# Output-bias add on VectorE and the first shared-expert gate/up unit on TensorE moved earlier in the projection and routing block

A Trainium2 kernel in raw Bass, reviewed for correctness before it was run.

## The reference

~~~python
import numpy as np
import jax
import jax.numpy as jnp
def _softmax(x, axis=-1):
    return jax.nn.softmax(x, axis=axis)
def _gelu(x):
    return jax.nn.gelu(x, approximate=True)
def _silu(x):
    return jax.nn.silu(x)
def _sigmoid(x):
    return jax.nn.sigmoid(x)
def _layernorm(x, axis=-1, eps=1e-05):
    m = jnp.mean(x, axis=axis, keepdims=True)
    v = jnp.var(x, axis=axis, keepdims=True)
    return (x - m) / jnp.sqrt(v + eps)
def _scatter_add(tgt, idx, src, axis=0):
    return tgt.at[idx].add(src)
def _segment_sum(src, seg, n):
    return jax.ops.segment_sum(src, seg, n)
kernel_name = 'mk_prb_d1_jaxref_r4_c44b06'
def setup_inputs(seed: int=0):
    np.random.seed(seed)
    _w = jnp.asarray
    def _L0_attn_setup():
        import jax, jax.numpy as jnp
        import numpy as np
        B, T, D = (4, 512, 256)
        H, Dh = (16, 64)
        key = jax.random.key(seed)
        ks = jax.random.split(key, 5)
        std_qkv = float(np.sqrt(2.0 / (Dh * D)))
        std_o = float(np.sqrt(2.0 / (D * Dh)))
        return {'x': jax.random.normal(ks[0], (B, T, D), dtype=jnp.float32), 'W_Q': jax.random.normal(ks[1], (H, Dh, D), dtype=jnp.float32) * std_qkv, 'b_Q': jnp.zeros((H, Dh), dtype=jnp.float32), 'W_K': jax.random.normal(ks[2], (H, Dh, D), dtype=jnp.float32) * std_qkv, 'b_K': jnp.zeros((H, Dh), dtype=jnp.float32), 'W_V': jax.random.normal(ks[3], (H, Dh, D), dtype=jnp.float32) * std_qkv, 'b_V': jnp.zeros((H, Dh), dtype=jnp.float32), 'W_O': jax.random.normal(ks[4], (H, D, Dh), dtype=jnp.float32) * std_o, 'b_O': jnp.zeros((D,), dtype=jnp.float32)}
    _L0_attn_in = _L0_attn_setup()
    def _L0_ffn_setup():
        import jax, jax.numpy as jnp
        import numpy as np
        E, K, H, I, SI = (32, 8, 256, 128, 512)
        CAP = 512
        LIMIT = 7.0
        SCALE = 2.5
        B, S = (2, 512)
        key = jax.random.key(seed)
        ks = jax.random.split(key, 8)
        s = 0.02
        return {'hidden_states': jax.random.normal(ks[0], (B, S, H), jnp.float32), 'router_weight': jax.random.normal(ks[1], (E, H), jnp.float32) * s, 'e_score_correction_bias': jnp.zeros((E,), jnp.float32), 'gate_up_proj': jax.random.normal(ks[2], (E, 2 * I, H), jnp.float32) * s, 'down_proj': jax.random.normal(ks[3], (E, H, I), jnp.float32) * s, 'shared_gate': jax.random.normal(ks[4], (SI, H), jnp.float32) * s, 'shared_up': jax.random.normal(ks[5], (SI, H), jnp.float32) * s, 'shared_down': jax.random.normal(ks[6], (H, SI), jnp.float32) * s}
    _L0_ffn_in = _L0_ffn_setup()
    _d = {'L0_attn_x': _L0_attn_in['x'], 'L0_attn_W_Q': _L0_attn_in['W_Q'], 'L0_attn_b_Q': _L0_attn_in['b_Q'], 'L0_attn_W_K': _L0_attn_in['W_K'], 'L0_attn_b_K': _L0_attn_in['b_K'], 'L0_attn_W_V': _L0_attn_in['W_V'], 'L0_attn_b_V': _L0_attn_in['b_V'], 'L0_attn_W_O': _L0_attn_in['W_O'], 'L0_attn_b_O': _L0_attn_in['b_O'], 'L0_ffn_router_weight': _L0_ffn_in['router_weight'], 'L0_ffn_e_score_correction_bias': _L0_ffn_in['e_score_correction_bias'], 'L0_ffn_gate_up_proj': _L0_ffn_in['gate_up_proj'], 'L0_ffn_down_proj': _L0_ffn_in['down_proj'], 'L0_ffn_shared_gate': _L0_ffn_in['shared_gate'], 'L0_ffn_shared_up': _L0_ffn_in['shared_up'], 'L0_ffn_shared_down': _L0_ffn_in['shared_down']}
    _x0 = _d['L0_attn_x']
    _d['L0_attn_x'] = jax.random.normal(jax.random.fold_in(jax.random.key(seed), 1), (2, 2048, 256), dtype=_x0.dtype)
    del _x0
    return _d
def reference(L0_attn_x, L0_attn_W_Q, L0_attn_b_Q, L0_attn_W_K, L0_attn_b_K, L0_attn_W_V, L0_attn_b_V, L0_attn_W_O, L0_attn_b_O, L0_ffn_router_weight, L0_ffn_e_score_correction_bias, L0_ffn_gate_up_proj, L0_ffn_down_proj, L0_ffn_shared_gate, L0_ffn_shared_up, L0_ffn_shared_down):
    def _L0_attn_ref(x, W_Q, b_Q, W_K, b_K, W_V, b_V, W_O, b_O):
        import jax, jax.numpy as jnp
        import numpy as np
        B, T, D = (4, 512, 256)
        H, Dh = (16, 64)
        Q = jnp.einsum('btd,hkd->bthk', x, W_Q) + b_Q
        K = jnp.einsum('btd,hkd->bthk', x, W_K) + b_K
        V = jnp.einsum('btd,hkd->bthk', x, W_V) + b_V
        d_head = W_Q.shape[1]
        scores = jnp.einsum('bqhk,bshk->bhqs', Q, K) / jnp.sqrt(jnp.asarray(d_head, x.dtype))
        attn = jax.nn.softmax(scores, axis=-1)
        out_h = jnp.einsum('bhqs,bshk->bqhk', attn, V)
        return jnp.einsum('bqhk,hdk->bqd', out_h, W_O) + b_O
    def _L0_ffn_ref(hidden_states, router_weight, e_score_correction_bias, gate_up_proj, down_proj, shared_gate, shared_up, shared_down):
        import jax, jax.numpy as jnp
        import numpy as np
        E, K, H, I, SI = (32, 8, 256, 128, 512)
        CAP = 512
        LIMIT = 7.0
        SCALE = 2.5
        B, S = (2, 512)
        b, s, _ = hidden_states.shape
        T = b * s
        x = hidden_states.reshape(T, H)
        logits = x.astype(jnp.float32) @ router_weight.astype(jnp.float32).T
        scores = jax.nn.sigmoid(logits)
        _, idx = jax.lax.top_k(scores + e_score_correction_bias, K)
        w = jnp.take_along_axis(scores, idx, axis=1)
        w = w / (w.sum(-1, keepdims=True) + 1e-20) * SCALE
        e_flat = idx.reshape(-1)
        onehot = jax.nn.one_hot(e_flat, E, dtype=jnp.int32)
        pos = jnp.cumsum(onehot, axis=0) - onehot
        pos = jnp.take_along_axis(pos, e_flat[:, None], axis=1)[:, 0]
        keep = pos < CAP
        slot = jnp.where(keep, e_flat * CAP + pos, E * CAP)
        tok = jnp.arange(T * K) // K
        buf = jnp.zeros((E * CAP + 1, H), x.dtype).at[slot].set(x[tok])
        xe = buf[:E * CAP].reshape(E, CAP, H)
        gu = jnp.einsum('ech,eoh->eco', xe, gate_up_proj)
        g, u = (gu[..., :I], gu[..., I:])
        g = jnp.minimum(g, LIMIT)
        u = jnp.clip(u, -LIMIT, LIMIT)
        h = jax.nn.silu(g) * u
        ye = jnp.einsum('eci,ehi->ech', h, down_proj)
        yp = ye.reshape(E * CAP, H)[jnp.minimum(slot, E * CAP - 1)]
        yp = jnp.where(keep[:, None], yp, 0.0) * w.reshape(-1)[:, None]
        routed = jax.ops.segment_sum(yp, tok, num_segments=T).reshape(b, s, H)
        shared = jax.nn.silu(hidden_states @ shared_gate.T) * (hidden_states @ shared_up.T) @ shared_down.T
        return routed + shared
    x = L0_attn_x
    xn = _layernorm(x, axis=-1)
    x = x + _L0_attn_ref(xn, L0_attn_W_Q, L0_attn_b_Q, L0_attn_W_K, L0_attn_b_K, L0_attn_W_V, L0_attn_b_V, L0_attn_W_O, L0_attn_b_O) + _L0_ffn_ref(xn, L0_ffn_router_weight, L0_ffn_e_score_correction_bias, L0_ffn_gate_up_proj, L0_ffn_down_proj, L0_ffn_shared_gate, L0_ffn_shared_up, L0_ffn_shared_down)
    return x
_drawn_inputs = setup_inputs
def setup_inputs(seed=0):
    import zlib
    import numpy as np
    out = dict(_drawn_inputs(seed))
    spreads = {'L0_attn_b_Q': (0.0, 2.0),
     'L0_attn_b_K': (0.0, 2.0),
     'L0_attn_b_V': (0.0, 2.0),
     'L0_attn_b_O': (0.0, 1.339),
     'L0_ffn_e_score_correction_bias': (0.0, 0.8)}
    factors = {'L0_attn_W_Q': 42.611,
     'L0_attn_W_K': 34.998,
     'L0_attn_W_V': 36.1,
     'L0_ffn_router_weight': 8.0,
     'L0_ffn_gate_up_proj': 8.0,
     'L0_ffn_down_proj': 8.0,
     'L0_ffn_shared_gate': 8.0,
     'L0_ffn_shared_up': 8.0,
     'L0_ffn_shared_down': 8.0}
    for name, (base, spread) in spreads.items():
        noise = np.random.default_rng([zlib.crc32(name.encode()), seed]).standard_normal(out[name].shape)
        drawn = base * np.exp(spread * noise) if base else spread * noise
        out[name] = jnp.asarray(drawn.astype(out[name].dtype))
    for name, factor in factors.items():
        out[name] = (out[name] * factor).astype(out[name].dtype)
    return out
~~~

## The kernel before

This version passed the check below.

Parts that the change does not touch are left out, as marked.

~~~python
from contextlib import ExitStack
import concourse.bass as bass
from concourse import mybir
F32 = mybir.dt.float32
F32R = mybir.dt.float32r
BF16 = mybir.dt.bfloat16
U32 = mybir.dt.uint32
ALU = mybir.AluOpType
ACT = mybir.ActivationFunctionType
AX = mybir.AxisListType
P = 128
B, T, D = 2, 2048, 256
TOK = B * T
NT = TOK // P
DK = D // P
H, DH = 16, 64
E, K = 32, 8
I, SI = 128, 512
CAP = 512
LIMIT, SCALE, EPS = 7.0, 2.5, 1e-5
CH = 512
NC = TOK // CH
TPC = CH // P
NS = T // P
SLOTS = E * CAP
# ... lines 26 to 34 left out
class Memory:
    def __init__(self, nc, stack, tag):
        self.nc, self.stack, self.tag = nc, stack, tag
    def sb(self, name, shape, dt=F32):
        return self.stack.enter_context(self.nc.sbuf_tensor(f"{self.tag}_{name}", shape, dt))
    def ps(self, name, shape, dt=F32):
        return self.stack.enter_context(self.nc.psum_tensor(f"{self.tag}_{name}", shape, dt))
    def sem(self, name):
        return self.stack.enter_context(self.nc.semaphore(f"{self.tag}_{name}"))
    def sems(self, name, n):
        return [self.sem(f"{name}{i}") for i in range(n)]
def project_and_route(nc, io, scr, keep, ahead):
    with ExitStack() as stack:
        m = Memory(nc, stack, "pr")
        ps = m.ps("ps", [P, 8, CH])
        x_sb = m.sb("x", [P, NT, D])
        xn = m.sb("xn", [P, NT, D])
        xnT = m.sb("xnT", [P, DK, TOK])
# ... lines 53 to 61 left out
        bv = m.sb("bv", [P, H * DH])
        bo = m.sb("bo", [P, D])
        eb = m.sb("eb", [P, E])
        stats = m.sb("stats", [P, NT, 6])
# ... lines 66 to 95 left out
        wr_loaded = m.sem("wr_loaded")
        weights_loaded = m.sem("weights_loaded")
        zero_made = m.sem("zero_made")
        zero_stored = m.sem("zero_stored")
# ... lines 100 to 136 left out
        XG = NT // 4
        ZR = SLOTS // P // 4
        N_WEIGHTS = 11
        ROUTED = 3
        ZEROS_FIRST = 10
        COUNTS_AT = 7
# ... lines 143 to 146 left out
        def _(sp):
            sp.dma_start(wr[:, :, :], io["wr"]).then_inc(wr_loaded, 16)
            for g in range(4):
                sp.dma_start(x_sb[:, g * XG:(g + 1) * XG, :],
                             io["x"][g * XG * P:(g + 1) * XG * P, :].rearrange("(t p) d -> p t d", p=P)
                             ).then_inc(x_loaded[g], 16)
            for dst, src in ((wq, io["wq"]), (wk, io["wk"]), (wv, io["wv"]), (wg, io["wg"]),
                             (wu, io["wu"]), (wd, io["wd"])):
                sp.dma_start(dst[:, :, :], src).then_inc(weights_loaded, 16)
            sp.dma_start(bq[:, :], io["bq"]).then_inc(weights_loaded, 16)
            sp.dma_start(bk[:, :], io["bk"]).then_inc(weights_loaded, 16)
            sp.dma_start(bv[:, :], io["bv"].partition_broadcast(P)).then_inc(weights_loaded, 16)
            sp.dma_start(bo[:, :], io["bo"].partition_broadcast(P)).then_inc(weights_loaded, 16)
            sp.dma_start(eb[:, :], io["eb"].partition_broadcast(P)).then_inc(weights_loaded, 16)
            sp.wait_ge(zero_made, 1)
            def zero_rows(g):
# ... lines 163 to 190 left out
                                 v_parts[n % 4].rearrange("p h a c -> p h (a c)").bitcast(F32)
                                 ).then_inc(v_stored[n % 4], 16)
            for q in range(2):
                sp.wait_ge(scattered[q], NT // 2 * K * 16)
            for e in range(2):
                load_expert(sp, io, scr, ahead, e, e)
            for n in range(4):
                sp.wait_ge(qk_stored[n], NC * H // 4 * 32)
            for n in range(4):
                sp.wait_ge(v_stored[n], 2 * NT // 4 * 16)
            sp.wait_ge(base_stored, NC * 16)
            sp.wait_ge(zero_stored, (ZR + 1) * 16)
        @block.gpsimd
        def _(pool):
            ident, n = keep["ident"], 0
            nc.gpsimd.memset(ident[:, :], 0.0)
            nc.gpsimd.memset(earlier[:, :], 1.0)
            nc.gpsimd.memset(onesb[:, :], 1.0)
            nc.gpsimd.memset(minus_half[:, :], -0.5).then_inc(pool_step, 1)
            pool.wait_ge(pool_step, 1)
            nc.gpsimd.affine_select(out=ident[:, :], in_=ident[:, :], compare_op=ALU.not_equal, fill=1.0,
                                    base=0, pattern=[[-1, P]], channel_multiplier=1)
            nc.gpsimd.affine_select(out=earlier[:, :], in_=earlier[:, :], compare_op=ALU.is_gt, fill=0.0,
                                    base=0, pattern=[[1, P]], channel_multiplier=-1)
            nc.gpsimd.iota(ebase[:, :, :], pattern=[[0, NT], [CAP, E]], base=1, channel_multiplier=0,
                           allow_small_or_imprecise_dtypes=True).then_inc(consts_made, 1)
            for g in range(4):
                tiles = slice(g * XG, (g + 1) * XG)
                wait_apart(pool, moments_done, g + 1, pool_waits)
                nc.gpsimd.tensor_scalar(veps[:, tiles], moments[:, tiles, 1], EPS, None, ALU.add
                                        ).then_inc(pool_step, 1)
                wait_apart(pool, pool_step, g + 2, pool_waits)
                nc.gpsimd.tensor_tensor(rstd[:, tiles], veps[:, tiles], minus_half[:, tiles], ALU.pow
                                        ).then_inc(rstd_done, 1)
            for c in range(ROUTED):
                for n, u, is_key, pair in qk_units(c):
                    pool.wait_ge(qk_sum, n + 1)
                    nc.gpsimd.tensor_tensor(part_lo[:, u % 4, :], qk_sums[:, u % 2, :],
                                            part_hi[:, u % 4, :].bitcast(F32), ALU.subtract).then_inc(qk_lo, 1)
            pool.wait_ge(index_done, 1)
            pool.wait_ge(zero_stored, (ZR + 1) * 16)
            def scatter(i):
                for q in range(2):
                    wait_apart(pool, scattered[q], i * (K * 16), pool_waits)
                    nc.gpsimd.tensor_copy(stage_i[:, q, :], keep["index"][:, bass.ds(2 * i + q, 1), :]
                                          .rearrange("p a k -> p (a k)"))
                    nc.gpsimd.tensor_copy(stage_x[:, q, :], xn[:, bass.ds(2 * i + q, 1), :]
                                          .rearrange("p a d -> p (a d)")).then_inc(staged, 1)
                    wait_apart(pool, staged, 2 * i + q + 1, pool_waits)
                    for k in range(K):
                        nc.gpsimd.indirect_dma_start(
                            out=scr["xbuf"][:, :],
                            out_offset=bass.IndirectOffsetOnAxis(ap=stage_i[:, q, k:k + 1], axis=0),
                            in_=stage_x[:, q, :], in_offset=None,
                            bounds_check=SLOTS - 1, oob_is_err=False).then_inc(scattered[q], 16)
            scatter(0)
            with pool.Fori(1, NT // 2) as i:
                scatter(i)
            for q in range(2):
                pool.wait_ge(scattered[q], NT // 2 * K * 16)
        @block.scalar
        def _(act):
            def sigmoid(c):
                act.wait_ge(logits_done, c + 1)
                wait_pos(act, scores_turned, c - 1)
                nc.scalar.activation(score_T[:, c % 2, :], ps[0:E, 6 + c % 2, :], ACT.Sigmoid
                                     ).then_inc(sigmoid_done, 1)
            for c in range(NC):
                for n in (2 * c, 2 * c + 1):
                    act.wait_ge(xt_ready, n + 1)
                    nc.scalar.copy(xnT[:, n % 2, c * CH:(c + 1) * CH], ps[:, n % 4, :]).then_inc(xnT_done, 1)
                if c:
                    sigmoid(c - 1)
            sigmoid(NC - 1)
            for half in range(2):
                act.wait_ge(scores_turned, (half + 1) * NC // 2)
                nc.scalar.copy(score[:, half * 16:half * 16 + 16, :],
                               ps[:, 4 + half, :].rearrange("p (t e) -> p t e", e=E)).then_inc(score_done, 1)
            def qk_high(c):
                for n, u, is_key, pair in qk_units(c):
                    bias = (bk if is_key else bq)[:, pair:pair + 1]
                    act.wait_ge(qk_ready, n + 1)
                    wait_pos(act, qk_stored[u % 4], (c * 4 + u // 4) * 32)
                    nc.scalar.activation(part_hi[:, u % 4, :], ps[:, 4 + u % 4, :], ACT.Identity, bias=bias
                                         ).then_inc(qk_hi, 1)
                    if isinstance(c, int):
                        wait_pos(act, qk_lo, n - 1)
                        nc.scalar.activation(qk_sums[:, u % 2, :], ps[:, 4 + u % 4, :], ACT.Identity, bias=bias
                                             ).then_inc(qk_sum, 1)
            for c in range(ROUTED):
                qk_high(c)
            with act.Fori(0, NC) as c:
                for u in range(4):
                    act.wait_ge(gu_ready, c * 4 + u + 1)
                    nc.scalar.activation(silu_g[:, u % 2, :], ps[:, 2 * (u % 2), :], ACT.Silu
                                         ).then_inc(silu_done, 1)
            with act.Fori(ROUTED, NC) as c:
                qk_high(c)
            for u in range(4):
                act.wait_ge(qk_stored[u], NC * H // 4 * 32)
            for n in range(2 * NT):
                act.wait_ge(v_summed, n + 1)
                wait_pos(act, v_stored[n % 4], (n // 4) * 16)
                nc.scalar.copy(v_parts[n % 4][:, :, 0, :],
                               v_sum[:, n % 2, :].rearrange("p (h c) -> p h c", c=DH)).then_inc(v_hi, 1)
        @block.vector
        def _(dve):
            nc.vector.memset(zeros, 0.0).then_inc(zero_made, 1)
            for g in range(4):
                tiles = range(g * XG, (g + 1) * XG)
                dve.wait_ge(x_loaded[g], 16)
                for t in tiles:
                    last = nc.vector.bn_stats(stats[:, t, :], x_sb[:, t, :])
                last.then_inc(stats_done, 1)
                dve.wait_ge(stats_done, g + 1)
                for t in tiles:
                    last = nc.vector.bn_aggr(moments[:, t, :], stats[:, t, :])
                last.then_inc(moments_done, 1)
                dve.wait_ge(moments_done, g + 1)
                dve.wait_ge(rstd_done, g + 1)
                for t in tiles:
                    last = nc.vector.tensor_scalar(xn[:, t, :], x_sb[:, t, :], moments[:, t, 0:1],
                                                   rstd[:, t:t + 1], ALU.subtract, ALU.mult)
                    if t % TPC == TPC - 1:
                        last.then_inc(xn_done, 1)
            steps = [0]
            def link(ins):
                steps[0] += 1
                ins.then_inc(route_step, 1)
                dve.wait_ge(route_step, steps[0])
            dve.wait_ge(score_done, 2)
            dve.wait_ge(weights_loaded, N_WEIGHTS * 16)
            link(nc.vector.tensor_tensor(key[:, :, :], score[:, :, :],
                                         eb[:, :].unsqueeze(1).to_broadcast([P, NT, E]), ALU.add))
            for t in range(NT):
                last = nc.vector.max(top[:, t, :], key[:, t, :])
            link(last)
            for t in range(NT):
                last = nc.vector.match_replace(ta[:, t, :], top[:, t, :], key[:, t, :], -3.0e38)
            link(last)
            nc.vector.tensor_tensor(maskb[:, :].rearrange("p (t e) -> p t e", e=E), ta[:, :, :], key[:, :, :],
                                    ALU.not_equal).then_inc(mask_done, 1)
            link(nc.vector.tensor_tensor(mask[:, :, :], ta[:, :, :], key[:, :, :], ALU.not_equal))
            link(nc.vector.tensor_tensor(weight[:, :, :], score[:, :, :], mask[:, :, :], ALU.mult))
            link(nc.vector.tensor_reduce(wsum[:, :], weight[:, :, :], AX.X, ALU.add))
            link(nc.vector.tensor_scalar(wsum[:, :], wsum[:, :], 1e-20, None, ALU.add))
            link(nc.vector.reciprocal(wsum[:, :], wsum[:, :]))
            link(nc.vector.tensor_tensor(weight[:, :, :], weight[:, :, :],
                                         wsum[:, :].unsqueeze(2).to_broadcast([P, NT, E]), ALU.mult))
            nc.vector.tensor_scalar(weight[:, :, :], weight[:, :, :], SCALE, None, ALU.mult)
            dve.wait_ge(counts_done, 1)
            counts = ps[:, 2:4, :].rearrange("p b (t e) -> p (b t) e", e=E)
            within = ps[:, 0:2, :].rearrange("p b (t e) -> p (b t) e", e=E)
            link(nc.vector.tensor_copy(ta[:, :, :], counts))
            a, b = ta, tb
            for s in (1, 2, 4, 8, 16):
                nc.vector.tensor_copy(b[:, 0:s, :], a[:, 0:s, :])
                link(nc.vector.tensor_tensor(b[:, s:NT, :], a[:, s:NT, :], a[:, 0:NT - s, :], ALU.add))
                a, b = b, a
            link(nc.vector.tensor_tensor(b[:, :, :], counts, a[:, :, :], ALU.subtract))
            nc.vector.tensor_tensor(a[:, :, :], within, b[:, :, :], ALU.subtract).then_inc(counts_read, 1)
            dve.wait_ge(counts_read, 1)
            link(nc.vector.scalar_tensor_tensor(out=b[:, :, :], in0=a[:, :, :], scalar=float(CAP),
                                                in1=mask[:, :, :], op0=ALU.is_lt, op1=ALU.mult))
            dve.wait_ge(consts_made, 1)
            link(nc.vector.tensor_tensor(a[:, :, :], a[:, :, :], ebase[:, :, :], ALU.add))
            link(nc.vector.tensor_tensor(key[:, :, :], a[:, :, :], b[:, :, :], ALU.mult))
            for t in range(NT):
                last = nc.vector.max(top[:, t, :], key[:, t, :])
            link(last)
            rows = ta[:, 0:K, :].rearrange("p k e -> p (k e)")
            flat = top[:, :, :].rearrange("p t k -> p (t k)")
            link(nc.vector.tensor_scalar(rows, flat, 0.0, float(SLOTS + 1), ALU.is_equal, ALU.mult))
            nc.vector.scalar_tensor_tensor(out=keep["index"][:, :, :].rearrange("p t k -> p (t k)"), in0=rows,
                                           scalar=-1.0, in1=flat, op0=ALU.add, op1=ALU.add
                                           ).then_inc(index_done, 1)
            dve.wait_ge(index_done, 1)
            for k in range(K):
                link(nc.vector.tensor_tensor(ta[:, :, :], key[:, :, :],
                                             top[:, :, k:k + 1].to_broadcast([P, NT, E]), ALU.is_equal))
                link(nc.vector.tensor_tensor(tb[:, :, :], ta[:, :, :], weight[:, :, :], ALU.mult))
                nc.vector.tensor_reduce(keep["gain"][:, :, k:k + 1], tb[:, :, :], AX.X, ALU.add)
            link(nc.vector.tensor_tensor(x_sb[:, :, :], x_sb[:, :, :],
                                         bo[:, :].unsqueeze(1).to_broadcast([P, NT, D]), ALU.add))
            def shared(c):
                for u in range(4):
                    dve.wait_ge(silu_done, c * 4 + u + 1)
                    if u == 0:
                        wait_pos(dve, down_ready, c)
                    nc.vector.tensor_tensor(hid[:, u, :], silu_g[:, u % 2, :], ps[:, 2 * (u % 2) + 1, :],
                                            ALU.mult).then_inc(hid_done, 1)
                dve.wait_ge(down_ready, c + 1)
                wait_pos(dve, base_stored, c * 16)
                for h in range(2):
                    last = nc.vector.tensor_tensor(base[:, 2 * h:2 * h + 2, :],
                                                   ps[:, 4 + h, :].rearrange("p (t d) -> p t d", d=D),
                                                   x_sb[:, bass.ds(c * TPC + 2 * h, 2), :], ALU.add)
                last.then_inc(base_done, 1)
            shared(0)
            with dve.Fori(1, NC) as c:
                shared(c)
            dve.wait_ge(qk_lo, ROUTED * H)
            with dve.Fori(ROUTED, NC) as c:
                for n, u, is_key, pair in qk_units(c):
                    bias = (bk if is_key else bq)[:, pair:pair + 1]
                    dve.wait_ge(qk_hi, n + 1)
                    nc.vector.scalar_tensor_tensor(out=part_lo[:, u % 4, :], in0=ps[:, 4 + u % 4, :], scalar=bias,
                                                   in1=part_hi[:, u % 4, :].bitcast(F32), op0=ALU.add,
                                                   op1=ALU.subtract).then_inc(qk_lo, 1)
            def v_low(n):
                dve.wait_ge(v_hi, n + 1)
                nc.vector.tensor_tensor(v_parts[n % 4][:, :, 1, :],
                                        v_sum[:, n % 2, :].rearrange("p (h c) -> p h c", c=DH),
                                        v_parts[n % 4][:, :, 0, :].bitcast(F32), ALU.subtract).then_inc(v_lo, 1)
            dve.wait_ge(zero_stored, (ZR + 1) * 16)
            for n in range(2 * NT):
                dve.wait_ge(v_ready, n + 1)
                wait_pos(dve, v_lo, n - 1)
                nc.vector.tensor_tensor(v_sum[:, n % 2, :], ps[:, n % 4, :],
                                        bv[:, (n % 2) * 512:(n % 2 + 1) * 512], ALU.add).then_inc(v_summed, 1)
                if n:
                    v_low(n - 1)
            v_low(2 * NT - 1)
        @block.tensor
        def _(pe):
            def logits(c):
                pe.wait_ge(xnT_done, 2 * c + 2)
                wait_pos(pe, sigmoid_done, c - 1)
                for k in range(DK):
                    last = nc.tensor.matmul(ps[0:E, 6 + c % 2, :], wr[:, k, :], xnT[:, k, c * CH:(c + 1) * CH],
                                            start=(k == 0), stop=(k == DK - 1))
                last.then_inc(logits_done, 1)
            def turn_scores(c):
                pe.wait_ge(sigmoid_done, c + 1)
                for t in range(c * TPC, (c + 1) * TPC):
                    last = nc.tensor.transpose(ps[:, 4 + t // 16, (t % 16) * E:(t % 16 + 1) * E],
                                               score_T[:, c % 2, t % TPC * P:(t % TPC + 1) * P],
                                               keep["ident"][0:E, 0:E])
                last.then_inc(scores_turned, 1)
            pe.wait_ge(consts_made, 1)
            for c in range(NC):
                pe.wait_ge(xn_done, c + 1)
                for k in range(DK):
                    n = 2 * c + k
                    wait_pos(pe, xnT_done, n - 3)
                    for j in range(TPC):
                        last = nc.tensor.transpose(ps[:, n % 4, j * P:(j + 1) * P],
                                                   xn[:, c * TPC + j, k * P:(k + 1) * P], keep["ident"][:, :])
                    last.then_inc(xt_ready, 1)
                if c == 0:
                    pe.wait_ge(wr_loaded, 16)
                if c:
                    logits(c - 1)
                if c > 1:
                    turn_scores(c - 2)
            logits(NC - 1)
            turn_scores(NC - 2)
            turn_scores(NC - 1)
            def counts():
                pe.wait_ge(mask_done, 1)
                for h in range(2):
                    nc.tensor.matmul(ps[:, h, :], earlier[:, :], maskb[:, h * 512:(h + 1) * 512],
                                     start=True, stop=True)
                    last = nc.tensor.matmul(ps[:, 2 + h, :], onesb[:, :], maskb[:, h * 512:(h + 1) * 512],
                                            start=True, stop=True)
                last.then_inc(counts_done, 1)
            pe.wait_ge(weights_loaded, N_WEIGHTS * 16)
            pe.wait_ge(score_done, 2)
            def qk(c):
                for n, u, is_key, pair in qk_units(c):
                    w = wk if is_key else wq
                    wait_pos(pe, qk_lo, n - 3)
                    for k in range(DK):
                        last = nc.tensor.matmul(ps[:, 4 + u % 4, :], w[:, k, pair * P:(pair + 1) * P],
                                                xnT[:, k, bass.ds(c * CH, CH)],
                                                start=(k == 0), stop=(k == DK - 1))
                    last.then_inc(qk_ready, 1)
                    if isinstance(c, int) and n == COUNTS_AT:
                        counts()
            def gate_up(c, u):
                wait_pos(pe, hid_done, c * 4 + u - 1)
                for bank, w in ((2 * (u % 2), wg), (2 * (u % 2) + 1, wu)):
                    for k in range(DK):
                        last = nc.tensor.matmul(ps[:, bank, :], w[:, k, u * P:(u + 1) * P],
                                                xnT[:, k, bass.ds(c * CH, CH)],
                                                start=(k == 0), stop=(k == DK - 1))
                last.then_inc(gu_ready, 1)
            def shared(c, following):
                for u in range(1, 4):
                    gate_up(c, u)
                if following:
                    gate_up(c + 1, 0)
                pe.wait_ge(hid_done, c * 4 + 4)
                wait_pos(pe, base_done, c)
                for j in range(TPC):
                    for u in range(4):
                        last = nc.tensor.matmul(ps[:, 4 + j // 2, (j % 2) * D:(j % 2 + 1) * D],
                                                hid[:, u, j * P:(j + 1) * P], wd[:, u, :],
                                                start=(u == 0), stop=(u == 3))
                last.then_inc(down_ready, 1)
            for c in range(ROUTED):
                qk(c)
            pe.wait_ge(counts_read, 1)
            pe.wait_ge(qk_lo, ROUTED * H)
            gate_up(0, 0)
            shared(0, True)
            with pe.Fori(1, NC - 1) as c:
                shared(c, True)
            shared(NC - 1, False)
            pe.wait_ge(base_done, NC)
            with pe.Fori(ROUTED, NC) as c:
                qk(c)
            for n in range(2 * NT):
                t, half = n // 2, n % 2
                wait_pos(pe, v_summed, n - 3)
                for k in range(DK):
                    last = nc.tensor.matmul(ps[:, n % 4, :], xnT[:, k, t * P:(t + 1) * P],
                                            wv[:, k, half * 512:(half + 1) * 512],
                                            start=(k == 0), stop=(k == DK - 1))
                last.then_inc(v_ready, 1)
def load_expert(sp, io, scr, ahead, e, q):
    sp.dma_start(ahead["xe"][:, q, :, :], scr["xbuf"][bass.ds(e * CAP, CAP), :]
                 .rearrange("(t p) d -> p t d", p=P)).then_inc(ahead["loaded"][q], 16)
    sp.dma_start(ahead["gu"][:, q, :, :], io["gu"][bass.ds(e, 1), :, :, :]
                 .rearrange("a p k o -> p (a k) o")).then_inc(ahead["loaded"][q], 16)
    sp.dma_start(ahead["dn"][:, q, :], io["dn"][bass.ds(e, 1), :, :]
                 .rearrange("a p d -> p (a d)")).then_inc(ahead["loaded"][q], 16)
def run_experts(nc, io, scr, keep, ahead):
    with ExitStack() as stack:
        m = Memory(nc, stack, "ex")
        ps = m.ps("ps", [P, 8, CH])
        CT = CAP // P
        xe, gu, dn, loaded = (ahead[name] for name in ("xe", "gu", "dn", "loaded"))
        xeT = m.sb("xeT", [P, 2, DK, CAP])
        gate = m.sb("gate", [P, 2, CAP])
        up = m.sb("up", [P, 2, CAP])
        silu_g = m.sb("silu_g", [P, 2, CAP])
        hid = m.sb("hid", [P, 2, CAP])
        dn_old = m.sb("dn_old", [P, 2, D])
        ye = m.sb("ye", [P, 2, CT, D])
        turned = m.sem("turned")
        xeT_done = m.sem("xeT_done")
        gu_ready = m.sem("gu_ready")
        gate_done = m.sem("gate_done")
        up_done = m.sem("up_done")
        silu_done = m.sem("silu_done")
        hid_done = m.sem("hid_done")
        dn_kept = m.sem("dn_kept")
        down_ready = m.sem("down_ready")
        ye_done = m.sem("ye_done")
        stored = m.sems("stored", 2)
        sp_waits, pool_waits = m.sem("sp_waits"), m.sem("pool_waits")
        block = stack.enter_context(nc.Block())
        @block.sync
        def _(sp):
            def load(i):
                for q in range(2):
                    e = 2 * i + q
                    wait_apart(sp, turned, 2 * i + q - 1, sp_waits)
                    wait_apart(sp, gu_ready, 2 * i + q - 1, sp_waits)
                    wait_apart(sp, dn_kept, 2 * i + q - 1, sp_waits)
                    load_expert(sp, io, scr, ahead, e, q)
            with sp.Fori(1, E // 2) as i:
                load(i)
        @block.gpsimd
        def _(pool):
            def store(i):
                for q in range(2):
                    e = 2 * i + q
                    wait_apart(pool, ye_done, 2 * i + q + 1, pool_waits)
                    pool.dma_start(scr["ye"][bass.ds(e * CAP, CAP), :].rearrange("(t p) d -> p t d", p=P),
                                   ye[:, q, :, :]).then_inc(stored[q], 16)
            with pool.Fori(0, E // 2) as i:
                store(i)
            for q in range(2):
                pool.wait_ge(stored[q], E // 2 * 16)
        @block.scalar
        def _(act):
            def turn(i, q):
                n = 2 * i + q
                act.wait_ge(turned, n + 1)
                nc.scalar.copy(xeT[:, q, :, :], ps[:, 0:2, :]).then_inc(xeT_done, 1)
            def down(i, q):
                n = 2 * i + q
                act.wait_ge(down_ready, n + 1)
                wait_pos(act, stored[q], i * 16)
                nc.scalar.copy(ye[:, q, :, :].rearrange("p t d -> p (t d)"),
                               ps[:, 2:4, :].rearrange("p b c -> p (b c)")).then_inc(ye_done, 1)
            def silu(i, q):
                n = 2 * i + q
                act.wait_ge(gate_done, n + 1)
                nc.scalar.activation(silu_g[:, q, :], gate[:, q, :], ACT.Silu).then_inc(silu_done, 1)
            for q in range(2):
                turn(0, q)
                silu(0, q)
            def both(i):
                for q in range(2):
                    turn(i, q)
                    down(i - 1, q)
                    silu(i, q)
            both(1)
            with act.Fori(2, E // 2) as i:
                both(i)
            for q in range(2):
                down(E // 2 - 1, q)
        @block.vector
        def _(dve):
            def hidden(i):
                for q in range(2):
                    n = 2 * i + q
                    dve.wait_ge(gu_ready, n + 1)
                    wait_pos(dve, down_ready, n - 1)
                    nc.vector.tensor_copy(dn_old[:, q, :], dn[:, q, :]).then_inc(dn_kept, 1)
                    nc.vector.tensor_scalar(gate[:, q, :], ps[:, 4 + 2 * q, :], LIMIT, None, ALU.min
                                            ).then_inc(gate_done, 1)
                    nc.vector.tensor_scalar(up[:, q, :], ps[:, 5 + 2 * q, :], LIMIT, -LIMIT, ALU.min, ALU.max
                                            ).then_inc(up_done, 1)
                    dve.wait_ge(up_done, n + 1)
                    dve.wait_ge(silu_done, n + 1)
                    nc.vector.tensor_tensor(hid[:, q, :], silu_g[:, q, :], up[:, q, :], ALU.mult
                                            ).then_inc(hid_done, 1)
            hidden(0)
            with dve.Fori(1, E // 2) as i:
                hidden(i)
        @block.tensor
        def _(pe):
            def turn(i, q):
                pe.wait_ge(loaded[q], i * 48 + 48)
                wait_pos(pe, xeT_done, 2 * i + q)
                for k in range(DK):
                    for t in range(CT):
                        last = nc.tensor.transpose(ps[:, k, t * P:(t + 1) * P],
                                                   xe[:, q, t, k * P:(k + 1) * P], keep["ident"][:, :])
                last.then_inc(turned, 1)
            def gate_up(i, q):
                n = 2 * i + q
                pe.wait_ge(xeT_done, n + 1)
# ... lines 628 to 642 left out
            for q in range(2):
                turn(0, q)
                gate_up(0, q)
            def both(i):
                for q in range(2):
                    turn(i, q)
                    down(i - 1, q)
                    gate_up(i, q)
            both(1)
            with pe.Fori(2, E // 2) as i:
# ... lines 653 to 655 left out
GT = 4
TILES = T // P
GROUPS = TILES // GT
PV_LAG = GT + 1
OUT_LAG = 2 * GT + 1
LAST = OUT_LAG + TILES
BANK = (4, 5, 7, 7)
FREED = (4, 4, 3, 1)
OUT_BANK = 4
BACK = (1, 1, 1, 2)
def attend(nc, io, scr, keep):
    with ExitStack() as stack:
# ... lines 668 to 795 left out
        def _(pool):
# ... lines 797 to 801 left out
            with pool.Fori(0, NT) as n:
# ... lines 803 to 809 left out
                for r in range(2):
# ... lines 811 to 815 left out
                    for k in range(4):
                        nc.gpsimd.tensor_scalar(rows[:, k, :], rows[:, k, :], g_gain[:, 4 * r + k:4 * r + k + 1],
                                                None, ALU.mult).then_inc(g_step, 1)
                        wait_apart(pool, g_step, n * (2 * K) + 8 * r + 2 * k + 1, pool_waits)
                        nc.gpsimd.tensor_tensor(rest[:, :], rest[:, :], rows[:, k, :], ALU.add).then_inc(g_step, 1)
                        wait_apart(pool, g_step, n * (2 * K) + 8 * r + 2 * k + 2, pool_waits)
                pool.dma_start(scr["rest"][:, bass.ds(n, 1), :].rearrange("p a d -> p (a d)"), rest[:, :]
# ... lines 823 to 937 left out
        def _(dve):
# ... lines 939 to 956 left out
            def body(b, h, s):
# ... lines 958 to 970 left out
                if s["out"]:
# ... lines 972 to 981 left out
                    nc.vector.scalar_tensor_tensor(out=acc[:, t, :], in0=ps[:, OUT_BANK, 0:D], scalar=inv[:, t:t + 1],
                                                   in1=acc[:, t, :], op0=ALU.mult, op1=ALU.add
                                                   ).then_inc(added, 1)
                    if isinstance(head, int) and (head - behind + 1) == H:
                        dve.wait_ge(rest_loaded[t % 2], 16 * (t // 2 + 1))
                        dve.wait_ge(added, n + 1)
                        nc.vector.tensor_tensor(acc[:, t, :], acc[:, t, :], rest_t[:, t % 2, :], ALU.add
                                                ).then_inc(finished, 1)
                if s["pv"] and s["pv"][2] == 0:
# ... lines 991 to 993 left out
                    dve.wait_ge(exp_done, 2 * GT * (group + 1))
                    nc.vector.tensor_tensor(total[:, tiles], half_sum[:, tiles, 0], half_sum[:, tiles, 1], ALU.add
                                            ).then_inc(sum_step, 1)
                    dve.wait_ge(sum_step, group + 1)
                    nc.vector.reciprocal(inv[:, tiles], total[:, tiles]).then_inc(inv_done, 1)
            over_heads(dve, body)
def build(nc, io):
    scr = {
        "xbuf": nc.dram_tensor("xbuf", (SLOTS, D), F32, kind="Internal").ap(),
        "ye": nc.dram_tensor("ye", (SLOTS + P, D), F32, kind="Internal").ap(),
        "q": nc.dram_tensor("q_parts", (2, H * DH, TOK), F32, kind="Internal").ap(),
        "k": nc.dram_tensor("k_parts", (2, H * DH, TOK), F32, kind="Internal").ap(),
        "v": nc.dram_tensor("v_parts", (H, P, NT, P), F32, kind="Internal").ap(),
        "base": nc.dram_tensor("base", (P, NT, D), F32, kind="Internal").ap(),
        "rest": nc.dram_tensor("rest", (P, NT, D), F32, kind="Internal").ap(),
# ... lines 1009 to 1027 left out
def kernel(**inputs):
# ... lines 1029 to 1036 left out
    laid = {
# ... lines 1038 to 1043 left out
        "bv": a["L0_attn_b_V"].reshape(H * DH),
        "bo": a["L0_attn_b_O"],
        "wo": np.concatenate([wo, wo], axis=1),
        "wr": halves(a["L0_ffn_router_weight"]),
# ... lines 1048 to 1056 left out
    for name, v in laid.items():
        v = np.ascontiguousarray(v)
        arrays[f"in_{name}"] = v
        io[name] = nc.dram_tensor(f"in_{name}", v.shape, mybir.dt.from_np(v.dtype), kind="ExternalInput").ap()
    io["out"] = nc.dram_tensor("out", (TOK, D), F32, kind="ExternalOutput").ap()
# ... lines 1062 to 1065 left out
~~~

## The change

The change fills idle time at the front of the projection and routing phase. VectorE adds the attention output bias to the residual `x_sb` while TensorE and ScalarE are still producing router scores, instead of after routing, just before the shared expert needs it. TensorE issues the first gate/up unit of the shared expert as soon as the routing counts have left PSUM banks 0 to 3, without waiting for the last low halves of the Q/K split. The arithmetic and the number of semaphore increments stay the same.

~~~diff
--- before.py
+++ after.py
@@ -317,10 +317,12 @@
             def link(ins):
                 steps[0] += 1
                 ins.then_inc(route_step, 1)
                 dve.wait_ge(route_step, steps[0])
+            dve.wait_ge(weights_loaded, N_WEIGHTS * 16)
+            link(nc.vector.tensor_tensor(x_sb[:, :, :], x_sb[:, :, :],
+                                         bo[:, :].unsqueeze(1).to_broadcast([P, NT, D]), ALU.add))
             dve.wait_ge(score_done, 2)
-            dve.wait_ge(weights_loaded, N_WEIGHTS * 16)
             link(nc.vector.tensor_tensor(key[:, :, :], score[:, :, :],
                                          eb[:, :].unsqueeze(1).to_broadcast([P, NT, E]), ALU.add))
             for t in range(NT):
                 last = nc.vector.max(top[:, t, :], key[:, t, :])
@@ -369,10 +371,8 @@
                 link(nc.vector.tensor_tensor(ta[:, :, :], key[:, :, :],
                                              top[:, :, k:k + 1].to_broadcast([P, NT, E]), ALU.is_equal))
                 link(nc.vector.tensor_tensor(tb[:, :, :], ta[:, :, :], weight[:, :, :], ALU.mult))
                 nc.vector.tensor_reduce(keep["gain"][:, :, k:k + 1], tb[:, :, :], AX.X, ALU.add)
-            link(nc.vector.tensor_tensor(x_sb[:, :, :], x_sb[:, :, :],
-                                         bo[:, :].unsqueeze(1).to_broadcast([P, NT, D]), ALU.add))
             def shared(c):
                 for u in range(4):
                     dve.wait_ge(silu_done, c * 4 + u + 1)
                     if u == 0:
@@ -490,10 +490,10 @@
                 last.then_inc(down_ready, 1)
             for c in range(ROUTED):
                 qk(c)
             pe.wait_ge(counts_read, 1)
+            gate_up(0, 0)
             pe.wait_ge(qk_lo, ROUTED * H)
-            gate_up(0, 0)
             shared(0, True)
             with pe.Fori(1, NC - 1) as c:
                 shared(c, True)
             shared(NC - 1, False)
~~~

## The check

The check is the build for the chip, then a run in the instruction-level simulator with its race detector on. The run must end, and the outputs must be finite and agree with the reference within bounds. The ways it can end:

A. it passes
B. a data race: two accesses to the same memory (SBUF, PSUM or DRAM) that nothing orders, a PSUM bank conflict among them
C. a semaphore race: a wait that different increments can meet, or an increment or clear that is not ordered with a wait and can change what the wait sees
D. deadlock or hang: instructions wait on each other for ever, whether the build finds the cycle, the simulator stops, or the run times out
E. NaN or inf turns up in an output or on the way
F. wrong values: finite, but they differ from the reference by more than the check allows
G. a read of memory that was never written or still holds another tile's data, or an access out of bounds
H. the build refuses the kernel: no space, an operand or instruction that the hardware rules do not allow, or a check of the builder such as low-precision accumulation
I. the chip stops the program with an error

## The review, before the run

**x_sb, VectorE against itself.** The riskiest edge is here. The normalisation loop reads `x_sb[:, t, :]` in 32 `tensor_scalar` instructions, eight per group, and the moved add then overwrites all of `x_sb` in place.

Groups 0 to 2 are closed. VectorE later waits on `stats_done` and `moments_done` values raised by instructions behind those reads. For group 3 (t = 24..31) the last own-engine wait, `dve.wait_ge(moments_done, g + 1)`, precedes the eight reads.

After those reads come only `last.then_inc(xn_done, 1)`, which VectorE never waits on, and `dve.wait_ge(weights_loaded, N_WEIGHTS * 16)`. The latter counts SP loads that do not depend on xn. So no semaphore orders the reads of tiles 24..31 before the write.

In the old position the edge came for free. `score_done` follows `scores_turned`, `sigmoid_done`, `logits_done`, `xnT_done`, `xt_ready` and finally `xn_done` = 8. The change puts the add in front of `dve.wait_ge(score_done, 2)` and loses that chain.

Whether this counts depends on how the detector treats a write after a read on one in-order engine. The surrounding code treats it as needing a wait:
- `wait_pos(dve, v_lo, n - 1)` serves only to let `v_low(n - 2)` finish reading `v_sum[:, n % 2, :]` before VectorE rewrites it. The ScalarE reader is already covered by the `v_hi` wait inside `v_low`.
- `dve.wait_ge(index_done, 1)` serves only to keep the read of `rows` (part of `ta`) ahead of the next write of `ta`.

No visible same-engine overwrite in the old version lacks such a wait. The Trainium skill's VectorE page says the pipeline drain is no data fence for read-after-write. In-order streaming probably keeps the values right here, so the exposure is a reported race and not wrong numbers.

**x_sb afterwards.** The add is linked, so `shared` reads finished data. All four `x_loaded` waits precede it, and `bo` is covered by 11 × 16 on `weights_loaded`.

**Removed trailing link.** The last `tensor_reduce` into `keep["gain"]` reads `tb` and now has no completion wait directly behind it. `shared` writes `hid` and `base`, which is safe unless one of them shares storage with `tb`. The declarations are not shown.

**gate_up(0, 0) on TensorE.** It writes banks 0 and 1. Their last readers are the xnT copies, closed by the `xnT_done` waits in `logits`, and the `within` subtract, closed by `pe.wait_ge(counts_read, 1)`. Q/K uses banks 4 to 7, so there is no bank conflict. `wg`, `wu` and `xnT` are already waited for.

`pe.wait_ge(qk_lo, ROUTED * H)` still precedes `shared(0, True)`, which writes banks 4 and 5. ScalarE can now run the first Silu while Pool finishes reading `qk_sums`. That is safe if `silu_g` and `qk_sums` are separate tensors. Rough sizes suggest some buffers in this block share space, so this is a second, smaller doubt.

**Counts.** `gu_ready` is still raised once per unit, 32 in all. `steps` and `route_step` shift together, and no other visible engine waits on `route_step`.

**Deadlock.** `weights_loaded` is issued by SP before its wait on `zero_made`, which is VectorE's first instruction. The earlier wait closes no cycle.

**Numerics and shapes.** xn is computed from `x_sb` before the bias in program order, and `x + bo` is the same operation as before. Shapes and dtypes are unchanged.

**Least trusted place:** the in-place add on `x_sb` directly behind the group 3 normalisation, with no wait on `xn_done`.

Chances: A 33%, B 59%, C 1%, D 2%, E 0.5%, F 2%, G 1%, H 1%, I 0.5%.

Forecast: B

## The result

The version failed with a data race.

~~~text
RaceCondition: Single-core race (core 0)
WRITE(pr_x) without proper synchronization with prior op READ(pr_x) which is DVE instruction #90, but this WRITE is only synchronized with DVE instructions through #89.
Prior Instruction I-1583 : DVE TensorScalarPtr wait:S[pr_rstd_done]>=4 out=[dt.float32@pr_xn_set+6144:[[8192, 128], [1, 256]]] in=[dt.float32@pr_x_set+6144:[[8192, 128], [1, 256]], dt.float32@pr_moments_set+48:[[64, 128], [1, 1]], dt.float32@pr_rstd_set+24:[[32, 128], [1, 1]]] op0=AluOpType.subtract reverse0=False op1=AluOpType.mult reverse1=False apply_transpose=False is_tensor_scalar_addr=False is_scalar_tensor_tensor=False is_tensor_tensor_scan=False negate_second_output=False 
Current Instruction I-1592 : DVE TensorTensor wait:S[pr_weights_loaded]>=176 out=[dt.float32@pr_x_set:[[8192, 128], [1, 8192]]] in=[dt.float32@pr_x_set:[[8192, 128], [1, 8192]], dt.float32@pr_bo_set:[[256, 128], [0, 32], [1, 256]]] op=AluOpType.add  update:S[pr_route_step]++1
~~~

## The repair

A later version passed the same check. Against the failing version:

~~~diff
--- before.py
+++ after.py
@@ -312,18 +312,19 @@
                     last = nc.vector.tensor_scalar(xn[:, t, :], x_sb[:, t, :], moments[:, t, 0:1],
                                                    rstd[:, t:t + 1], ALU.subtract, ALU.mult)
                     if t % TPC == TPC - 1:
                         last.then_inc(xn_done, 1)
             steps = [0]
             def link(ins):
                 steps[0] += 1
                 ins.then_inc(route_step, 1)
                 dve.wait_ge(route_step, steps[0])
+            dve.wait_ge(xn_done, NC)
             dve.wait_ge(weights_loaded, N_WEIGHTS * 16)
             link(nc.vector.tensor_tensor(x_sb[:, :, :], x_sb[:, :, :],
                                          bo[:, :].unsqueeze(1).to_broadcast([P, NT, D]), ALU.add))
             dve.wait_ge(score_done, 2)
             link(nc.vector.tensor_tensor(key[:, :, :], score[:, :, :],
                                          eb[:, :].unsqueeze(1).to_broadcast([P, NT, E]), ALU.add))
             for t in range(NT):
                 last = nc.vector.max(top[:, t, :], key[:, t, :])
             link(last)
~~~

## Why

**The cause.** The moved `link(nc.vector.tensor_tensor(x_sb[:, :, :], x_sb[:, :, :], ...` overwrites all of `x_sb`. It now stands just behind the normalisation loop, whose `tensor_scalar(xn[:, t, :], x_sb[:, t, :], ...)` reads the same buffer. Nothing between the two waits for the last group of those reads.

**Counting to the message.** VectorE's first instruction is `nc.vector.memset(zeros, 0.0)`, #1. Each group g has 8 `bn_stats`, 8 `bn_aggr` and 8 `tensor_scalar`, 24 in all. Groups 0 to 2 therefore take #2 to #73. Group 3 has `bn_stats` #74 to #81, `bn_aggr` #82 to #89 and `tensor_scalar` #90 to #97.

The read that the tool names starts at offset 6144. With 256 elements per tile that is tile 24, the first of group 3, which is #90. Its wait `S[pr_rstd_done]>=4` agrees, since g + 1 = 4.

The last increment raised by VectorE itself that VectorE waits on before the add is `dve.wait_ge(moments_done, g + 1)` at g = 3. That increment belongs to #89, hence "only synchronized with DVE instructions through #89". The next waits are `rstd_done`, raised by Pool before the reads begin, and `weights_loaded` at 11 × 16 = 176, raised by SP loads. Neither depends on #90 to #97.

Program order on VectorE did not satisfy the detector for this write after a read. The tool names only #90; by the same count #91 to #97 were equally uncovered.

**Why the old place was ordered.** The add stood behind `dve.wait_ge(score_done, 2)`, which follows `xn_done` = 8 through TensorE and ScalarE. It also stood behind many `link` waits on `route_step`, raised by VectorE instructions later than #97. The move put it in front of both.

**The repair.** `dve.wait_ge(xn_done, NC)` is the whole of it. NC is 4096 / 512 = 8. `xn_done` rises once per `t % TPC == TPC - 1`, so 32 / 4 = 8 times, and the eighth rise comes from tile 31, #97. The wait thus carries VectorE's knowledge from #89 to #97, past every read of `x_sb` in the loop.

This is a cure: it is a completion wait on the reading instructions themselves. It also keeps the add ahead of the `score_done` wait, as the change wanted.

**Unrelated lines.** The repair leaves `gate_up(0, 0)` in front of `pe.wait_ge(qk_lo, ROUTED * H)`, leaves the add's old place empty, and leaves the order of the `weights_loaded` and `score_done` waits. The repaired version passes with all of these, so none of them is a fault once the group 3 reads are waited for.

**Not settled.** The failing run stopped at the race, so whether its outputs would have been right is not shown. What either version costs or gains in time is not shown either.

## On a chip

Harm on a chip is unlikely, though no chip run is shown. The Trainium skill's TensorE page calls VectorE's queue strict FIFO, and by the code the add must stream 6144 elements per partition before it writes tile 24, long after the short reads ahead of it should have finished. The stale data that the skill's VectorE page measured without a semaphore is read-after-write; this fault is write-after-read, so what is shown supports the checker's objection and not a wrong value.

## The review in hindsight

The review was right, and placed the fault at the exact pair of instructions. The deciding step was to list every wait between the group 3 reads and the add and ask who raises each: "So no semaphore orders the reads of tiles 24..31 before the write." The message says the same with #89 and #90.

The open question was whether the detector accepts program order for a write after a read on one engine. The review answered it from the code, by finding waits such as `wait_pos(dve, v_lo, n - 1)` and `dve.wait_ge(index_done, 1)` whose only use is to hold a VectorE write behind a VectorE read. That evidence was good, and the run confirmed it.

One omission is small. The review says the old edge came through `score_done` and that the change "loses that chain". The old place also had a nearer edge: the `link` waits on `route_step`, raised by VectorE instructions behind the reads. Each of them alone would have covered #90 to #97.

Its two smaller doubts, the removed trailing `link` and ScalarE's earlier Silu, were marked as depending on unseen declarations. The repaired version keeps both changes and passes.

## What to carry to other kernels

When an in-place update moves earlier on its own engine, list the earlier reads of that buffer on the same engine and find the wait that covers the last of them; for this write after a read on VectorE the detector did not accept program order alone. By this detector's count, a wait on VectorE's own increment covers VectorE's instructions only up to the one that raised it, so number the instructions and compare. An instruction in the middle of a chain of completion waits may be ordered by waits written for other data, and a move can drop that ordering without touching any semaphore line of its own.
